# A change to a kernel

A Trainium2 kernel in raw Bass. Each change is traced through the code before it is run; then its result is given, and at the end why.

## The inputs

From the reference program:

~~~python
kernel_name = 'mk_conv_seq_d4_conv_nchw512_r2_6983b7'
~~~

The reference program's inputs, by name, type and shape:

~~~text
x: float32 [8, 256, 32, 32]
L0_conv_w_proj: float32 [256, 768]
L0_conv_b_proj: float32 [768]
L0_conv_w_out: float32 [256, 256]
L0_conv_b_out: float32 [256]
L1_conv_gn_w: float32 [256]
L1_conv_gn_b: float32 [256]
L1_conv_wq: float32 [256, 256]
L1_conv_bq: float32 [256]
L1_conv_wk: float32 [256, 256]
L1_conv_bk: float32 [256]
L1_conv_wv: float32 [256, 256]
L1_conv_bv: float32 [256]
L1_conv_wo: float32 [256, 256]
L1_conv_bo: float32 [256]
L2_conv_f_w: float32 [256, 256]
L2_conv_f_b: float32 [256]
L2_conv_g_w: float32 [256, 256]
L2_conv_g_b: float32 [256]
L2_conv_h_w: float32 [256, 256]
L2_conv_h_b: float32 [256]
L2_conv_o_w: float32 [256, 256]
L2_conv_o_b: float32 [256]
L3_conv_w_qk: float32 [256, 256]
L3_conv_b_qk: float32 [256]
L3_conv_w_v: float32 [256, 256]
L3_conv_b_v: float32 [256]
L3_conv_mix_weight: float32 [2, 32]
L3_conv_w_out: float32 [256, 256]
L3_conv_bn_weight: float32 [256]
L3_conv_bn_bias: float32 [256]
~~~

## The kernel

This version passes the check below. Parts that the changes do not touch are left out, as marked.

~~~python
from contextlib import ExitStack
import concourse.bass as bass
from concourse import mybir
F32 = mybir.dt.float32
F32R = mybir.dt.float32r
ALU = mybir.AluOpType
ACT = mybir.ActivationFunctionType
X = mybir.AxisListType.X
P = 128
B = 8
C = 256
N = 1024
CT = C // P
NT = N // P
HALF = N // 2
HEADS = 8
D = C // HEADS
G = P // D
NG = HEADS // G
IMAX = 96
NMAX = 2 * NT
K0 = IMAX + NMAX
HT = NT // 2
SEG = D // HT
UNITS = [(g, half) for g in range(NG) for half in range(2)]
SUMMED = 6
POOL_BOTH = (1, 2, 4)
DEPTH = 4
SLOTS = 3
WIN = 16
POOLED = 16
N2 = POOLED * POOLED
def adder(g, half, jt, pair):
    if jt == 0 or jt >= SUMMED:
        return None
    if (g, half) == UNITS[-1]:
        return "vector"
    return "pool" if pair == 0 or jt in POOL_BOTH else "vector"
def next_unit(g, half):
    k = UNITS.index((g, half)) + 1
    return UNITS[k] if k < len(UNITS) else None
# ... lines 42 to 47 stand in the diff
    return g, h, HT * half + t
def tensor_steps():
    s = [("qk0", t, g) for g in range(NG) for t in range(2)]
    for k in range(G * HT):
        s += [("v0", k // 3 - 1)] if k in (3, 6, 9, 12) else []
        s += [("s0", *rows_of(UNITS[0], k))]
# ... lines 54 to 62 stand in the diff
        s += [("pv0", *u, NT - 1), ("m0", *next_unit(*u)), ("den0", *u)] if next_unit(*u) else (
            [("den0", *u), ("pv0", *u, NT - 1)])
    s += [("ex0", *UNITS[-1]), ("out0", 1)]
    for layer in (1, 2):
# ... lines 67 to 74 left out
        s += [("pv", layer, NT - 2)]
        s += [("den", layer, 1), ("pv", layer, NT - 1)]
    s += [("kt", 0), ("kt", 1), ("qv",), ("mt",), ("g",), ("smt", 0), ("smt", 1), ("z", 0), ("z", 1)]
    return s
def scalar_steps():
# ... lines 80 to 88 stand in the diff
        s += [("std", layer)] + [("norm_hi", layer, k, ct) for k in range(2) for ct in range(CT)]
        s += [("qk_hi", layer, t, ct) for t in range(2) for ct in range(CT)]
        s += [("v_hi", 1, 0)] if layer == 1 else []
# ... lines 92 to 98 left out
    s += [("kt_exp", 0), ("x_hi", 0), ("x_hi", 1), ("kt_exp", 1), ("mix_exp",), ("smt_hi", 0), ("g_hi", 0), ("g_hi", 1)]
    s += [("smt_hi", 1), ("z_kept", 0), ("z_kept", 1)]
    return s
# ... lines 102 to 108 stand in the diff
            s += [("rec0", *last), ("rows0", *last)] if last and jt == 0 else []
            s += [("res", *last)] if last and jt == 2 else []
            s += [("x1", 0, ct) for ct in range(CT)] if u == UNITS[-1] and jt == 5 else []
# ... lines 112 to 121 stand in the diff
    for layer in (1, 2):
        s += [("mv", layer, 0), ("mv", layer, 1)]
        s += [("gn_dev",), ("gn",)] if layer == 1 else []
# ... lines 125 to 147 left out
    s += [("win_sum", 1), ("win_rec", 1), ("sm", 1)]
    s += [("mix", k) for k in range(4)] + [("mix_sum",), ("mix_rec",), ("mix_pi",)]
    s += [("smt_lo", 0), ("g_lo", 0), ("g_lo", 1), ("smt_lo", 1)]
# ... lines 151 to 158 stand in the diff
    def __init__(self, names):
        assert len(set(names)) == len(names)
        self.names, self.count, self.place = names, len(names), {n: k + 1 for k, n in enumerate(names)}
    def at(self, b, *name):
        return (b + 1) * self.count + self.place[name]
    def before(self, b, *name):
        return b * self.count + self.place[name]
    def start(self):
        self.todo = list(self.names)
# ... lines 168 to 178 stand in the diff
        "qk": ("vector", "qk_lo", *rest), "s": ("vector", "max", *rest), "v": ("vector", "v_lo", *rest),
# ... lines 180 to 186 stand in the diff
                    L3_bn_w, L3_bn_b, out):
# ... lines 188 to 201 stand in the diff
    w3f_dram = nc.dram_tensor("w3f_scratch", (P, CT, 2 * C), F32, kind="Internal").ap()
    wo3_dram = nc.dram_tensor("wo3_scratch", (P, CT, C), F32, kind="Internal").ap()
    x3_dram = nc.dram_tensor("x3_scratch", (B, P, CT, N), F32, kind="Internal").ap()
    with ExitStack() as ctx:
# ... lines 206 to 234 left out
        mask8 = sb("mask8", [NMAX, NT])
# ... lines 236 to 244 left out
        raw = sb("raw", [P, N])
# ... lines 246 to 254 left out
        side, rows0, fin_side = shared["side"], shared["rows0"], shared["fin_side"]
# ... lines 256 to 259 left out
        stage, p0, qk_r, fin_qk = (shared[n] for n in ("stage", "p0", "qk_r", "fin_qk"))
# ... lines 261 to 272 left out
        fin_rest, stack = shared["fin_rest"], shared["stack"]
        fin = [(v[:, 0], v[:, 1]) for v in (fin_side, fin_qk[:, 1], fin_split, fin_qk[:, 0],
                                            fin_rest[:, 0], fin_rest[:, 1], fin_rest[:, 2])]
        fin.append((zbuf[:], act[:]))
# ... lines 277 to 284 stand in the diff
        maxima = small[:, 0:G * NT]
        negmax = small[:, 32:32 + G * NMAX].rearrange("p (h s t) -> p h s t", h=G, s=2)
        stats = small[:, 96:120].rearrange("p (t k s) -> p t k s", t=CT, k=2)
        mv = small[:, 120:124].rearrange("p (t s) -> p t s", t=CT)
        mh = sb("mh", [P, G, NT], F32R)
# ... lines 290 to 295 left out
        weights_in = [sem(f"weights_in{k}") for k in range(13)]; vectors_in = sem("vectors_in"); consts_made = sem("consts_made")
        setup_tensor = sem("setup_tensor"); setup_scalar = sem("setup_scalar"); setup_vector = sem("setup_vector")
        tensor_done = sem("tensor_done"); scalar_done = sem("scalar_done")
        vector_done = sem("vector_done"); pool_done = sem("pool_done")
        w3_kept = sem("w3_kept"); w3_back = sem("w3_back")
        x_loaded = sem("x_loaded"); act_loaded = sem("act_loaded")
        stacked = [[sem(f"stacked{g}{h}") for h in range(G)] for g in range(NG)]
# ... lines 303 to 307 left out
        U = CT * C
# ... lines 309 to 311 left out
        def _(sp):
            sp.dma_start(stage[:, 0:3 * U].rearrange("p (t n) -> p t n", t=CT),
                         L0_w_proj.rearrange("(t p) n -> p t n", p=P)).then_inc(weights_in[0], 16)
# ... lines 315 to 386 left out
        def _(pool):
# ... lines 388 to 413 left out
            pe.memset(win_r[:, 0:1], 1.0).then_inc(pool_done, gps.count)
            with pool.Fori(0, B) as b:
                gps.start()
                for u in UNITS:
                    for jt in range(1, SUMMED):
# ... lines 419 to 425 stand in the diff
                                if adder(*u, jt - 1, pair) == "pool":
                                    pool.wait_ge(pool_done, gps.at(b, "add0", *u, jt - 1, pair))
                                else:
                                    pool.wait_ge(vector_done, vector.at(b, "add0", *u, jt - 1, pair))
                            total = acc0[:, u[1], pair, :]
# ... lines 431 to 436 stand in the diff
                for k in range(10):
                    half, part = divmod(k, 5)
                    if part == 0:
                        pool.wait_ge(vector_done, vector.at(b, "x", 2, half, 1))
                        y = slice(half * POOLED, (half + 1) * POOLED)
                        rows = slice(half * POOLED // 2, (half + 1) * POOLED // 2)
                        below = slice(max(rows.start, 1), rows.stop)
                        above = slice(below.start - 1, below.stop - 1)
                    if k:
                        pool.wait_ge(pool_done, gps.at(b, "pool", k - 1, CT - 1))
                    for ct in range(CT):
# ... lines 448 to 454 left out
                        pe.tensor_tensor(o, i0, i1, op).then_inc(pool_done, gps.one("pool", k, ct))
# ... lines 456 to 458 left out
                pe.tensor_tensor(w, w, win_r[:, 0:w4].rearrange("p (w a) -> p w a", a=1).broadcast_to((P, w4, WIN)),
                                 ALU.mult).then_inc(pool_done, gps.one("sm", 0))
                assert not gps.todo
        @block.scalar
        def _(act_e):
            sc = nc.scalar
# ... lines 465 to 471 stand in the diff
                for s in range(3):
                    sc.activation(w0h[:, ct, s, :].rearrange("p (h d) -> p h d", h=HEADS), w0[:, ct, s], ID
                                  ).then_inc(setup_scalar, 1)
            act_e.wait_ge(weights_in[1], 16)
            sc.activation(wo0h[:].rearrange("p t n -> p (t n)"), stage[:, 3 * U:4 * U], ID).then_inc(setup_scalar, 1)
            act_e.wait_ge(consts_made, 16)
            sc.activation(ones_r[:], ones[:], ID).then_inc(setup_scalar, 1)
            sc.activation(max_in[:], raw[:], ID).then_inc(setup_scalar, 1)
            flat = lambda w: w[:].rearrange("p t n -> p (t n)")
            for k, dst in enumerate((flat(wqk[1, "q", "h"]), flat(wqk[1, "k", "h"]), acc0[:, 0, 0, 0:U],
                                     flat(wqk[2, "q", "h"]), flat(wqk[2, "k", "h"]), acc0[:, 0, 1, 0:U],
                                     flat(w3h), None, flat(wo3))):
                act_e.wait_ge(setup_tensor, k + 1)
                src = tile[k % SLOTS][:, 0:U]
                src3 = src.rearrange("p (t n) -> p t n", t=CT)
                if k == 7:
                    sc.activation(w3f[:, :, C:], src3, ID).then_inc(setup_scalar, 1)
                else:
                    sc.activation(dst, src, ID).then_inc(setup_scalar, 1)
                if k == 6:
                    sc.activation(w3f[:, :, 0:C], src3, ID).then_inc(setup_scalar, 1)
            for k in range(2):
                act_e.wait_ge(setup_tensor, 10 + k)
                sc.activation(flat(wqk[1 + k, "v", "h"]), tile[k][:, 0:U], ID).then_inc(setup_scalar, 1)
            act_e.wait_ge(vectors_in, 16 * NVEC)
            sc.activation(b3_parts[:], b3row[:, 0:C], ID).then_inc(setup_scalar, 1)
            act_e.wait_ge(x_loaded, 16)
            act_e.wait_ge(setup_tensor, 12)
            for ct in range(CT):
                sc.activation(xh[:, ct, :], x_in[:, ct, :], ID).then_inc(setup_scalar, 1)
            sc.activation(pairs[:, 46:47], ones[:, 0:1], ID).then_inc(scalar_done, scalar.count)
            with act_e.Fori(0, B) as b:
                scalar.start()
                def qk0_hi(t, g):
                    sc.activation(qk_r[:, t, 0, g, :], tile_wait(b, "qk0", t, g), ID, bias=col(("bq0", "bk0")[t], g)
# ... lines 507 to 510 left out
                act_e.wait_ge(vector_done, vector.before(b, "x_lo", 1))
                for k in range(4):
                    sc.activation(v0[:, 2 * k:2 * k + 2, :].rearrange("p t n -> p (t n)"), tile_wait(b, "v0", k)[:, 0:HALF],
                                  ID).then_inc(scalar_done, scalar.one("v0_kept", k))
                def summed(u, jt, pair):
                    if jt >= SUMMED:
                        act_e.wait_ge(tensor_done, tensor.at(b, "den0", *u))
                    elif adder(*u, max(jt, 1), pair) == "pool":
# ... lines 519 to 551 stand in the diff
                res_hi(*UNITS[-1])
                for layer in (1, 2):
                    act_e.wait_ge(vector_done, vector.at(b, "var", layer))
                    sc.activation(y2, veps, ACT.Sqrt).then_inc(scalar_done, scalar.one("std", layer))
                    act_e.wait_ge(vector_done, vector.at(b, "shift", layer))
# ... lines 557 to 561 left out
                    for t in range(2):
                        for ct in range(CT):
                            sc.activation(qk_r[:, t, 0, ct, :], tile_wait(b, "qk", layer, t, ct), ID,
                                          bias=col(f"b{'qk'[t]}{layer}", ct)
                                          ).then_inc(scalar_done, scalar.one("qk_hi", layer, t, ct))
                    def v_hi(l, k):
                        sc.activation(vh[:, 4 * k:4 * k + 4, :].rearrange("p t n -> p (t n)"),
                                      tile_wait(b, "v", l, k), ID).then_inc(scalar_done, scalar.one("v_hi", l, k))
                    def feat_hi(k):
                        dst = side[:, 0] if layer == 1 else xh
                        for ct in range(CT):
                            act_e.wait_ge(vector_done, vector.at(b, "x", layer, k, ct))
# ... lines 574 to 579 left out
                    sc.activation(pairs[:, 46:47], ones[:, 0:1], ACT.Exp).then_inc(scalar_done, scalar.one("exp_table", layer))
                    def pv_out(half):
                        act_e.wait_ge(tensor_done, tensor.at(b, "pv", layer, 4 * half + 3))
                        if half:
                            act_e.wait_ge(vector_done, vector.at(b, "x", layer, 0, 1))
                        sc.activation(raw[:], pv[:], ID).then_inc(scalar_done, scalar.one("pv_out", layer, half))
                    scale = float(C) ** -0.5 if layer == 1 else 1.0
                    for n in range(NT):
                        if n >= 2:
                            act_e.wait_ge(tensor_done, tensor.at(b, "pv", layer, n - 2))
# ... lines 590 to 593 left out
                        scores = tile_wait(b, "st", layer, n)
# ... lines 595 to 630 left out
            act_e.wait_ge(bn_steps, 3)
            sc.activation(y2, veps, ACT.Sqrt).then_inc(bn_steps, 1)
            act_e.wait_ge(bn_steps, 11)
            for b in FIN_ORDER:
                if b < B - 1:
                    act_e.wait_ge(bn_in[b], 32)
                z = fin[b][0]
                for ct in range(CT):
                    sc.activation(z[:, ct, :], z[:, ct, :], ID, bias=col("bnshift", ct),
                                  scale=col("bnscale", ct)).then_inc(bn_scaled, 1)
        @block.vector
        def _(dve):
            ve = nc.vector
            TT, STT, TS = ve.tensor_tensor, ve.scalar_tensor_tensor, ve.tensor_scalar
# ... lines 645 to 648 left out
            for ct in range(CT):
                for s in range(3):
                    v = lambda w: w[:, ct, s, :].rearrange("p (h d) -> p h d", h=HEADS)
                    TT(v(w0l), w0[:, ct, s], f(v(w0h)), ALU.subtract).then_inc(setup_vector, 1)
            TT(flat(wo0l), stage[:, 3 * U:4 * U], f(flat(wo0h)), ALU.subtract).then_inc(setup_vector, 1)
            for k, hi, lo in ((0, wqk[1, "q", "h"], wqk[1, "q", "l"]), (1, wqk[1, "k", "h"], wqk[1, "k", "l"]),
# ... lines 655 to 657 left out
                TT(flat(lo), tile[k % SLOTS][:, 0:U], f(flat(hi)), ALU.subtract).then_inc(setup_vector, 1)
            for k in range(2):
                dve.wait_ge(setup_scalar, 20 + k)
                TT(flat(wqk[1 + k, "v", "l"]), tile[k][:, 0:U], f(flat(wqk[1 + k, "v", "h"])), ALU.subtract
                   ).then_inc(setup_vector, 1)
            dve.wait_ge(setup_tensor, 12)
# ... lines 664 to 669 stand in the diff
                    TS(v(dst), v(heads_mask), mixcol[:, src:src + 1], None, ALU.mult).then_inc(setup_vector, 1)
            TT(gn_rest[:], ident[:], gn_avg[:], ALU.subtract).then_inc(setup_vector, 1)
# ... lines 672 to 684 stand in the diff
                TT(xl[:, ct, :], x_in[:, ct, :], f(xh[:, ct, :]), ALU.subtract).then_inc(setup_vector, 1)
            ve.memset(small[:], 0.0)
            ve.memset(pairs[:, 47:48], 1.0).then_inc(vector_done, vector.count)
            with dve.Fori(0, B) as b:
                vector.start()
                def own(*step):
                    dve.wait_ge(vector_done, vector.at(b, *step))
                def tile_wait(*name):
                    dve.wait_ge(tensor_done, tensor.at(b, *name))
                    return tile[slot(*name)]
                def scalar_wait(*step):
                    dve.wait_ge(scalar_done, scalar.at(b, *step))
                def qk0_lo(t, g):
                    scalar_wait("qk0_hi", t, g)
                    STT(qk_r[:, t, 1, g, :], tile[slot("qk0", t, g)][:], col(("bq0", "bk0")[t], g),
                        f(qk_r[:, t, 0, g, :]), ALU.add, ALU.subtract).then_inc(vector_done, vector.one("qk0_lo", t, g))
                def max0(g, h, it):
                    t = tile_wait("s0", g, h, it)
                    ve.tensor_reduce(maxima[:, h * NT + it:h * NT + it + 1], t[:], X, ALU.max
                                     ).then_inc(vector_done, vector.one("max0", g, h, it))
                def negate(key, heads, ts, last):
# ... lines 706 to 708 left out
                    TS(hi, m3, -1.0, None, ALU.mult).then_inc(vector_done, vector.one("neg_hi", *key))
                    own("neg_hi", *key)
                    ve.tensor_copy(negmax[:, 0:heads, 0, ts], f(hi)).then_inc(vector_done, vector.one("neg_copy", *key))
                    STT(negmax[:, 0:heads, 1, ts], m3, -1.0, f(hi), ALU.mult, ALU.subtract
                        ).then_inc(vector_done, vector.one("neg_lo", *key))
                def spread(dst, src, ts):
                    n = ts.stop - ts.start
                    return TT(dst.rearrange("p (t n) -> p t n", t=n),
# ... lines 717 to 723 stand in the diff
                        if adder(*u, jt - 1, pair) == "vector":
                            own("add0", *u, jt - 1, pair)
                        else:
                            dve.wait_ge(pool_done, gps.at(b, "add0", *u, jt - 1, pair))
                    total = acc0[:, u[1], pair, :]
                    first = p0[:, 0, pair, :] if jt == 1 else total
                    TT(total, first, p0[:, jt % DEPTH, pair, :], ALU.add
                       ).then_inc(vector_done, vector.one("add0", *u, jt, pair))
                def max_rows(g, half):
# ... lines 733 to 739 stand in the diff
                    den = tile_wait("den0", *u)
                    ve.reciprocal(rec0[:], den[:, 0:P]).then_inc(vector_done, vector.one("rec0", *u))
                    own("rec0", *u)
                    TT(rows0[:], rec0[:].rearrange("p (a n) -> p a n", a=1).broadcast_to((P, HT, P)),
                       seg_own[:].rearrange("p (t a) -> p t a", a=1).broadcast_to((P, HT, P)), ALU.mult
                       ).then_inc(vector_done, vector.one("rows0", *u))
                def normalise0(u):
                    scalar_wait("pv0_out", *u)
                    ex = tile_wait("ex0", *u)
                    s = slice(u[1] * HALF, (u[1] + 1) * HALF)
                    TT(raw[:, s], raw[:, s], ex[:, 0:HALF], ALU.mult).then_inc(vector_done, vector.one("res", *u))
# ... lines 751 to 765 stand in the diff
                        ve.bn_stats(stats[:, ct, k, :], act[:, ct, k * HALF:(k + 1) * HALF]
                                    ).then_inc(vector_done, vector.one("stat", layer, k, ct))
                def aggregate(layer):
# ... lines 769 to 772 left out
                for g in range(NG):
                    for t in range(2):
                        if g == 0 and t == 1:
                            dve.wait_ge(z_stored, 16 * b)
                            dve.wait_ge(x3_stored, 16 * b)
                            dve.wait_ge(pool_done, gps.before(b, "pool", 9, CT - 1))
# ... lines 779 to 782 left out
                for u in UNITS:
                    last, following = last_unit(*u), next_unit(*u)
                    for jt in range(NT):
# ... lines 786 to 789 left out
                        if not following and jt == 5:
                            x1(0)
                        for pair in range(2):
                            if following:
# ... lines 794 to 801 stand in the diff
                statistics(1, 0)
                inverse0(UNITS[-1])
                normalise0(UNITS[-1])
                res_lo(*UNITS[-1])
# ... lines 806 to 808 left out
                for layer in (1, 2):
# ... lines 810 to 823 left out
                    if layer == 1:
                        t = tile_wait("gn")
# ... lines 826 to 829 left out
                        TS(veps, t[:, 4:6], 1e-6, None, ALU.add).then_inc(vector_done, vector.one("var", 1))
                        mean = t[:, 0:2]
                    else:
                        TS(veps, mv[:, :, 1], 1e-5, None, ALU.add).then_inc(vector_done, vector.one("var", 2))
# ... lines 834 to 904 left out
                    def add(n):
# ... lines 906 to 909 left out
                        first = p12[:, 0, :] if n % 4 == 1 else acc[:]
# ... lines 911 to 1030 left out
        def _(pe):
            mm = nc.tensor.matmul
            halves = [slice(0, HALF), slice(HALF, N)]
# ... lines 1034 to 1043 left out
            for k in range(9):
                if k >= SLOTS:
                    pe.wait_ge(setup_scalar, 10 + k - SLOTS)
                    pe.wait_ge(setup_vector, (8, 9, 9, 10, 11, 11)[k - SLOTS])
                pe.wait_ge(weights_in[2 + k], 16)
# ... lines 1049 to 1055 left out
            pe.wait_ge(setup_vector, 12)
            pe.wait_ge(vectors_in, 16 * NVEC)
            for k in range(2):
                pe.wait_ge(weights_in[11 + k], 16)
                wv = stage[:, (13 + k) * U:(14 + k) * U].rearrange("p (t n) -> p t n", t=CT)
                wo = acc0[:, 0, k, 0:U].rearrange("p (t n) -> p t n", t=CT)
# ... lines 1062 to 1066 left out
            for k in range(2):
                wo = acc0[:, 0, k, 0:U].rearrange("p (t n) -> p t n", t=CT)
                for ot in range(CT):
# ... lines 1070 to 1075 stand in the diff
            mm(tile[0][:, 0:P], ones[:], ident[:], start=True, stop=True).then_inc(tensor_done, tensor.count)
            with pe.Fori(0, B) as b:
                tensor.start()
                def scalar_wait(*step):
                    pe.wait_ge(scalar_done, scalar.at(b, *step))
# ... lines 1081 to 1089 stand in the diff
                    for s in halves:
                        ins = three(o[:, s], [[w[:, kt_, t, g * P:(g + 1) * P] for kt_ in kts] for w in (w0h, w0l)],
                                    [[v[:, kt_, s] for kt_ in kts] for v in (xh, xl)])
                    ins.then_inc(tensor_done, tensor.one("qk0", t, g))
                def s0(g, h, it):
                    if it == 0 or it == HT:
                        pe.wait_ge(stacked[g][h], 48 * b + 48)
                    o = free("s0", g, h, it)
                    for s in halves:
                        ins = mm(o[:, s], stack[0:IMAX, 0, g, h, it * P:(it + 1) * P], stack[0:IMAX, 1, g, h, s],
                                 start=True, stop=True)
                    ins.then_inc(tensor_done, tensor.one("s0", g, h, it))
                def m0(g, half):
# ... lines 1103 to 1124 stand in the diff
                        ins = mm(pv[D * h:D * h + D, halves[half]], v0[:, jt, g * P + D * h:g * P + D * h + D],
                                 p0[:, jt % DEPTH, h // 2, halves[h % 2]], start=jt == 0, stop=jt == NT - 1)
                    ins.then_inc(tensor_done, tensor.one("pv0", g, half, jt))
                def den0(g, half):
                    for pair in range(2):
                        if adder(g, half, SUMMED - 1, pair) == "pool":
                            pe.wait_ge(pool_done, gps.at(b, "add0", g, half, SUMMED - 1, pair))
                        else:
                            vector_wait("add0", g, half, SUMMED - 1, pair)
# ... lines 1134 to 1140 stand in the diff
                            for h in range(G):
                                i = (h % 2) * HALF + t * P
                                ins = mm(o[D * h:D * h + D, 0:P], seg, src[:, h // 2, i:i + P],
                                         start=t == 0 and jt == SUMMED - 1, stop=t == HT - 1 and jt == NT - 1)
                    ins.then_inc(tensor_done, tensor.one("den0", g, half))
                def ex0(g, half):
                    o = free("ex0", g, half)
                    vector_wait("rows0", g, half)
                    mm(o[:, 0:HALF], heads_mask[:], rows0[:], start=True, stop=True
                       ).then_inc(tensor_done, tensor.one("ex0", g, half))
                def out0(k):
                    o = free("out0", k)
                    for g, part_w, part in ((0, 0, 0), (0, 1, 0), (0, 0, 1), (1, 0, 0), (1, 1, 0), (1, 0, 1)):
                        if (g, part_w) == (1, 0):
# ... lines 1155 to 1161 stand in the diff
                                     stop=(g, part) == (1, 1))
                    ins.then_inc(tensor_done, tensor.one("out0", k))
                pe.wait_ge(scalar_done, scalar.before(b, "x_hi", CT - 1))
                pe.wait_ge(vector_done, vector.before(b, "x_lo", CT - 1))
# ... lines 1166 to 1175 left out
                for k in range(G * HT):
                    if k in (3, 6, 9, 12):
                        v0_tile(k // 3 - 1)
                    s0(*rows_of(UNITS[0], k))
                m0(*UNITS[0])
# ... lines 1181 to 1190 stand in the diff
                            ex0(*last)
                        if not following and jt == 4:
                            out0(0)
                    if following:
# ... lines 1195 to 1202 left out
                for layer in (1, 2):
                    if layer == 1:
                        vector_wait("mv", 1, 1)
# ... lines 1206 to 1210 left out
                        vector_wait("gn")
                        mm(o[:, 4:6], gn_avg[:], gsq, start=False, stop=True
                           ).then_inc(tensor_done, tensor.one("pv_groups"))
                    def v_tile(k):
                        if layer == 2 and k == 1:
                            vector_wait("feat_lo", 2, 1, CT - 1)
# ... lines 1217 to 1253 left out
                    def scores(n):
# ... lines 1255 to 1265 left out
                    def values(n):
# ... lines 1267 to 1273 left out
                        for q in range(2):
                            j = 2 * jp + q
                            for ct in range(CT):
                                ins = three(pv[:, halves[ct]], [[v[:, j, ct * P:(ct + 1) * P]] for v in (vh, vl)],
                                            [[p[:, n % 2, halves[q]]] for p in (ph, pl)],
                                            first=jp == 0 and q == 0, last=jp == 3 and q == 1)
                        ins.then_inc(tensor_done, tensor.one("pv", layer, n))
# ... lines 1281 to 1384 left out
~~~

## The check

Each version is built for the chip and then run in the instruction-level simulator with its race detector on. The run must end, and the outputs must be finite and agree with the reference within bounds. A version can fail by a data race, a semaphore race, a deadlock, NaN or inf, wrong values, a read of memory that it has not written, or a refusal by the build. The simulator fills memory that was never written with NaN and refuses most reads of bytes that still belong to an earlier tile. The race detector takes semaphore waits and drains, with what follows from them, as order. Queue order serves between TensorE's matmuls and transposes, except in the row-tile case below; on another engine it does not order a compute instruction's write after an earlier compute instruction's read, whatever the distance. It also counts as data races, when nothing orders them, two engines on one PSUM bank and 32-partition quadrant, reads included; two matmuls from different row tiles of one tiling mode into one bank and quadrant; and two Pool instructions in which different Q7 cores both read or both write the same 16 partitions, the cores being counted from each operand's start partition. A wait on an engine's compute instruction covers its earlier compute instructions. Most reads of SBUF or PSUM bytes last written under another tensor's name are refused, padding included.

## Change 1, to the kernel above

~~~diff
--- before.py
+++ after.py
@@ -42,6 +42,17 @@
 def last_unit(g, half):
     k = UNITS.index((g, half))
     return UNITS[k - 1] if k else None
+def score_tiles(g, half):
+    return 2 if (g, half) == UNITS[-1] else G
+def heads_of(g, half, k):
+    n = G // score_tiles(g, half)
+    return range(n * k, n * k + n)
+def exp_of(g, half, jt, pair):
+    return ("exp0", g, half, jt, score_tiles(g, half) // 2 * (pair + 1) - 1)
+def key_tile(g, half):
+    if next_unit(g, half):
+        return ("s0", 0), ("st0", 0), ("st0", 1), ("s0", 1), ("st0", 2), ("st0", 3)
+    return ("st0", 0), ("st0", 1)
 def rows_of(unit, k):
     g, half = unit
     h, t = divmod(k, HT)
@@ -54,9 +65,8 @@
     s += [("m0", 0, 0)]
     for u in UNITS:
         for jt in range(NT):
-            for pair in range(2):
-                s += [("st0", *u, jt, pair)]
-                s += [("s0", *rows_of(next_unit(*u), 2 * jt + pair))] if next_unit(*u) else []
+            for kind, k in key_tile(*u):
+                s += [("st0", *u, jt, k)] if kind == "st0" else [("s0", *rows_of(next_unit(*u), 2 * jt + k))]
             s += [("pv0", *u, jt - 1)] if jt else []
             s += [("ex0", *last_unit(*u))] if last_unit(*u) and jt == 1 else []
             s += [("out0", 0)] if u == UNITS[-1] and jt == 4 else []
@@ -80,9 +90,10 @@
     s = [("qk0_hi", t, g) for g in range(NG) for t in range(2)]
     s += [("v0_kept", k) for k in range(4)]
     for u in UNITS:
+        s += [("pv0_out", *last_unit(*u))] if last_unit(*u) else []
+        s += [("max_cols", *u, t) for t in range(HT)]
         for jt in range(NT):
-            s += [("pv0_out", *last_unit(*u))] if last_unit(*u) and jt == 0 else []
-            s += [("exp0", *u, jt, pair) for pair in range(2)]
+            s += [("exp0", *u, jt, k) for k in range(score_tiles(*u))]
             s += [("res_hi", *last_unit(*u))] if last_unit(*u) and jt == 2 else []
     s += [("pv0_out", *UNITS[-1]), ("res_hi", *UNITS[-1])]
     for layer in (1, 2):
@@ -102,7 +113,7 @@
 def vector_steps():
     s = [("qk0_lo", t, g) for g in range(NG) for t in range(2)]
     s += [("max0", *rows_of(UNITS[0], k)) for k in range(G * HT)]
-    s += [(n, 0, 0) for n in ("neg_hi", "neg_copy", "neg_lo")] + [("max_rows", 0, 0, h) for h in range(G)]
+    s += [(n, 0, 0) for n in ("neg_hi", "neg_copy", "neg_lo")] + [("max_rows", 0, 0, h) for h in range(G // 2)]
     for u in UNITS:
         last, following = last_unit(*u), next_unit(*u)
         for jt in range(NT):
@@ -112,10 +123,9 @@
             for pair in range(2):
                 s += [("max0", *rows_of(following, 2 * jt + pair))] if following else []
                 s += [("add0", *u, jt - 1, pair)] if jt and adder(*u, jt - 1, pair) == "vector" else []
-            s += [("res_lo", *last)] if last and jt == 3 else []
         if following:
             s += [(n, *following) for n in ("neg_hi", "neg_copy", "neg_lo")]
-            s += [("max_rows", *following, h) for h in range(G)]
+            s += [("max_rows", *following, h) for h in range(G // 2)]
     s += [("stat", 1, 0, ct) for ct in range(CT)]
     s += [(n, *UNITS[-1]) for n in ("rec0", "rows0", "res", "res_lo")]
     s += [("x1", 1, ct) for ct in range(CT)] + [("stat", 1, 1, ct) for ct in range(CT)]
@@ -151,8 +161,11 @@
     s += [("z_stat", ct, k) for ct in range(CT) for k in range(2)]
     return s
 def pool_steps():
-    s = [("add0", *u, jt, pair) for u in UNITS for jt in range(NT) for pair in range(2)
-         if adder(*u, jt, pair) == "pool"]
+    s = []
+    for u in UNITS:
+        for jt in range(1, SUMMED):
+            s += [("add0", *u, jt, pair) for pair in range(2) if adder(*u, jt, pair) == "pool"]
+            s += [("res_lo", *last_unit(*u))] if last_unit(*u) and jt == 1 else []
     s += [("pool", k, ct) for k in range(10) for ct in range(CT)] + [("sm", 0)]
     return s
 class Steps:
@@ -168,11 +181,13 @@
     def one(self, *name):
         assert self.todo.pop(0) == name, name
         return 1
-def last_reader(name):
+def last_readers(name):
     kind, rest = name[0], name[1:]
-    return {
+    if kind == "m0":
+        return ("vector", "max_rows", *rest, G // 2 - 1), ("scalar", "max_cols", *rest, HT - 1)
+    return ({
         "qk0": ("vector", "qk0_lo", *rest), "v0": ("scalar", "v0_kept", *rest),
-        "s0": ("vector", "max0", *rest), "m0": ("vector", "max_rows", *rest, G - 1),
+        "s0": ("vector", "max0", *rest),
         "st0": ("scalar", "exp0", *rest), "den0": ("vector", "rec0", *rest),
         "ex0": ("vector", "res", *rest), "out0": ("vector", "x1", *rest, CT - 1),
         "gn": ("vector", "offset", 1),
@@ -180,7 +195,7 @@
         "m": ("vector", "max_in", *rest), "st": ("scalar", "exp" if rest[-1:] != (NT - 1,) else "exp_hi", *rest), "den": ("vector", "out", *rest),
         "kt": ("vector", "kt_sub", *rest), "qv": ("vector", "qv_in"), "mt": ("vector", "kbar"),
         "g": ("vector", "g_lo", CT - 1), "smt": ("vector", "smt_lo", *rest), "z": ("scalar", "z_kept", *rest),
-    }[kind]
+    }[kind],)
 def conv_seq_kernel(nc, x, L0_w_proj, L0_b_proj, L0_w_out, L0_b_out, L1_gn_w, L1_gn_b, L1_wq, L1_bq,
                     L1_wk, L1_bk, L1_wv, L1_bv, L1_wo, L1_bo, L2_f_w, L2_f_b, L2_g_w, L2_g_b, L2_h_w,
                     L2_h_b, L2_o_w, L2_o_b, L3_w_qk, L3_b_qk, L3_w_v, L3_b_v, L3_mix, L3_w_out,
@@ -188,14 +203,42 @@
     tensor, scalar, vector, gps = (Steps(f()) for f in (tensor_steps, scalar_steps, vector_steps, pool_steps))
     tiles = [n for n in tensor.names if not n[0].startswith("pv")]
     place = {n: k for k, n in enumerate(tiles)}
+    home, rings = {}, {"whole": 0, "rows": 0, "scores": 0}
+    for n in tiles:
+        kind, unit, looped = n[0], n[1:3], False
+        if kind in ("st0", "den0"):
+            looped = unit != UNITS[-1]
+        elif kind == "s0":
+            looped = n[3] // HT + n[1] > 0
+        elif kind == "m0":
+            looped = unit != UNITS[0]
+        elif kind == "ex0":
+            looped = next_unit(*unit) not in (None, UNITS[-1])
+        ring = ("scores" if kind == "st0" else "rows") if looped else "whole"
+        if ring == "scores":
+            home[n] = ((2, 0), (2, 1), (3, 1 - n[2]))[rings[ring] % 3]
+        else:
+            home[n] = (rings[ring] % (2 if ring == "rows" else SLOTS), None)
+        rings[ring] += 1
     def slot(*name):
-        return place[name] % SLOTS
-    def leaver(b, *name):
-        k = place[name]
-        former = tiles[k - SLOTS] if k >= SLOTS else [n for n in tiles if slot(*n) == k][-1]
-        engine, *step = last_reader(former)
-        steps = {"scalar": scalar, "vector": vector}[engine]
-        return engine, (steps.at if k >= SLOTS else steps.before)(b, *step)
+        assert home[name][1] is None
+        return home[name][0]
+    def banks(name):
+        k, half = home[name]
+        return [(k, q) for q in range(2) if half in (None, q)]
+    def leavers(b, *name):
+        k, found = place[name], {}
+        for bank in banks(name):
+            users = [n for n in tiles[k + 1:] + tiles[:k] if bank in banks(n)]
+            if bank[0] == SLOTS:
+                users = [n for n in tiles[:k] if bank in banks(n) and n[1:3] == name[1:3]]
+            for engine, *step in last_readers(users[-1]) if users else ():
+                steps = {"scalar": scalar, "vector": vector}[engine]
+                now = place[users[-1]] < k
+                found[engine] = max(found.get(engine, (False, 0, None)), (now, steps.place[tuple(step)], tuple(step)))
+        return [(engine, ({"scalar": scalar, "vector": vector}[engine].at if now
+                          else {"scalar": scalar, "vector": vector}[engine].before)(b, *step))
+                for engine, (now, _, step) in found.items()]
     x_v = x.rearrange("b (t p) h w -> b p t (h w)", p=P)
     out_v = out.rearrange("b (t p) h w -> b p t (h w)", p=P)
     z_dram = nc.dram_tensor("z_scratch", (B, P, CT, N), F32, kind="Internal").ap()
@@ -277,8 +320,12 @@
         FIN_ORDER = [B - 1, *range(B - 1)]
         tile = [ctx.enter_context(nc.psum_tensor(f"tile{k}", [P, N], F32)) for k in range(SLOTS)]
         pv = ctx.enter_context(nc.psum_tensor("pv", [P, N], F32))
+        def where(*name):
+            k, half = home[name]
+            t = (*tile, pv)[k]
+            return t[:] if half is None else t[:, half * HALF:(half + 1) * HALF]
         names = ["bq0", "bk0", "bv0", "bo0", "gnw", "gnb", "bq1", "bk1", "bv1", "bo1", "bq2", "bk2",
-                 "bv2", "bo2", "b3", "bnw", "bnb", "bvo1", "bvo2", "scale", "shift", "bnscale", "bnshift"]
+                 "bv2", "bo2", "b3", "bnw", "bnb", "bvo0", "bvo1", "bvo2", "scale", "shift", "bnscale", "bnshift"]
         def col(name, ct=None):
             k = 2 * names.index(name)
             return cols[:, k:k + 2] if ct is None else cols[:, k + ct:k + ct + 1]
@@ -419,7 +466,7 @@
                         for pair in range(2):
                             if adder(*u, jt, pair) != "pool":
                                 continue
-                            pool.wait_ge(scalar_done, scalar.at(b, "exp0", *u, jt, pair))
+                            pool.wait_ge(scalar_done, scalar.at(b, *exp_of(*u, jt, pair)))
                             if u[0] == 1 and jt == 1:
                                 pool.wait_ge(tensor_done, tensor.at(b, "den0", 0, u[1]))
                             if jt > 1:
@@ -431,6 +478,12 @@
                             first = p0[:, 0, pair, :] if jt == 1 else total
                             pe.tensor_tensor(total, first, p0[:, jt % DEPTH, pair, :], ALU.add
                                              ).then_inc(pool_done, gps.one("add0", *u, jt, pair))
+                        if jt == 1 and last_unit(*u):
+                            g, half = last_unit(*u)
+                            cols_ = slice(half * HALF, (half + 1) * HALF)
+                            pool.wait_ge(scalar_done, scalar.at(b, "res_hi", g, half))
+                            pe.tensor_tensor(side[:, 1, g, cols_], raw[:, cols_], side[:, 0, g, cols_].bitcast(F32),
+                                             ALU.subtract).then_inc(pool_done, gps.one("res_lo", g, half))
                 a5 = act[:].rearrange("p t (y c s) -> p t y c s", y=2 * POOLED, s=2)
                 r5 = row_sum[:].rearrange("p t (y s) c -> p t y s c", s=2)
                 x4 = xp[:].rearrange("p t (y c) -> p t y c", y=POOLED)
@@ -465,7 +518,7 @@
             ID = ACT.Identity
             def tile_wait(b, *name):
                 act_e.wait_ge(tensor_done, tensor.at(b, *name))
-                return tile[slot(*name)][:]
+                return where(*name)
             act_e.wait_ge(weights_in[0], 16)
             w0 = stage[:, 0:3 * U].rearrange("p (t h s d) -> p t s h d", t=CT, h=HEADS, s=3)
             for ct in range(CT):
@@ -519,33 +572,43 @@
                         act_e.wait_ge(pool_done, gps.at(b, "add0", *u, max(jt, 1), pair))
                     else:
                         act_e.wait_ge(vector_done, vector.at(b, "add0", *u, max(jt, 1), pair))
-                def exp0(u, jt, pair):
+                def exp0(u, jt, k):
                     former = (u, jt - DEPTH) if jt >= DEPTH else (last_unit(*u), jt + NT - DEPTH)
-                    if former[0]:
+                    heads = heads_of(*u, k)
+                    pair = heads[0] // 2
+                    if former[0] and heads[0] % 2 == 0:
                         act_e.wait_ge(tensor_done, tensor.at(b, "pv0", *former[0], former[1]))
                         summed(*former, pair)
-                    sc.activation(p0[:, jt % DEPTH, pair, :], tile_wait(b, "st0", *u, jt, pair), ACT.Exp,
-                                  scale=float(D) ** -0.5).then_inc(scalar_done, scalar.one("exp0", *u, jt, pair))
+                    first = heads[0] % 2 * HALF
+                    sc.activation(p0[:, jt % DEPTH, pair, first:first + len(heads) * HALF], tile_wait(b, "st0", *u, jt, k),
+                                  ACT.Exp, scale=float(D) ** -0.5).then_inc(scalar_done, scalar.one("exp0", *u, jt, k))
+                def max_cols(g, half):
+                    m = tile_wait(b, "m0", g, half)[0:NMAX, HALF:HALF + G // 2 * P].rearrange("p (h n) -> p h n", n=P)
+                    for t in range(HT):
+                        it = HT * half + t
+                        sc.activation(stack[IMAX:K0, 0, g, G // 2:G, it * P:(it + 1) * P], m, ID, scale=mask8[:, it:it + 1]
+                                      ).then_inc(scalar_done, scalar.one("max_cols", g, half, t))
                 def pv0_out(g, half):
                     act_e.wait_ge(tensor_done, tensor.at(b, "pv0", g, half, NT - 1))
                     if g == 1:
-                        act_e.wait_ge(vector_done, vector.at(b, "res_lo", 0, half))
+                        act_e.wait_ge(pool_done, gps.at(b, "res_lo", 0, half))
                     s = slice(half * HALF, (half + 1) * HALF)
                     sc.activation(raw[:, s], pv[:, s], ID).then_inc(scalar_done, scalar.one("pv0_out", g, half))
                 def res_hi(g, half):
                     act_e.wait_ge(vector_done, vector.at(b, "res", g, half))
                     s = slice(half * HALF, (half + 1) * HALF)
-                    sc.activation(side[:, 0, g, s], raw[:, s], ID, bias=col("bv0", g)
+                    sc.activation(side[:, 0, g, s], raw[:, s], ID
                                   ).then_inc(scalar_done, scalar.one("res_hi", g, half))
                 for s in stacked[0] + stacked[1]:
                     act_e.wait_ge(s, 48 * b + 48)
                 for u in UNITS:
                     last = last_unit(*u)
+                    if last:
+                        pv0_out(*last)
+                    max_cols(*u)
                     for jt in range(NT):
-                        if last and jt == 0:
-                            pv0_out(*last)
-                        for pair in range(2):
-                            exp0(u, jt, pair)
+                        for k in range(score_tiles(*u)):
+                            exp0(u, jt, k)
                         if last and jt == 2:
                             res_hi(*last)
                 pv0_out(*UNITS[-1])
@@ -664,6 +727,7 @@
             dve.wait_ge(vectors_in, 16 * NVEC)
             for k in range(2):
                 TT(col(f"bvo{k + 1}"), pv[:, 2 * k:2 * k + 2], col(f"bo{k + 1}"), ALU.add).then_inc(setup_vector, 1)
+            TT(col("bvo0"), pv[:, 4:6], col("bo0"), ALU.add).then_inc(setup_vector, 1)
             for m in range(2):
                 for dst, src in ((mix_own, m), (mix_other, 1 - m)):
                     v = lambda w: w[:].rearrange("p (h m e) -> p m h e", h=G, m=2)[:, m]
@@ -672,13 +736,13 @@
             first_rows = ident[:].rearrange("p (h t e) -> p h t e", h=G, e=SEG)[:, :, :, 0]
             TT(seg_own[:], first_rows[:, 0], first_rows[:, 1], ALU.add).then_inc(setup_vector, 1)
             for h in range(2, G):
-                dve.wait_ge(setup_vector, 20 + h)
+                dve.wait_ge(setup_vector, 21 + h)
                 TT(seg_own[:], seg_own[:], first_rows[:, h], ALU.add).then_inc(setup_vector, 1)
             TT(mask8[:], ident[0:NMAX, 0:NT], ident[0:NMAX, NT:NMAX], ALU.add).then_inc(setup_vector, 1)
             dve.wait_ge(setup_scalar, 22)
             TT(tmp[:, 0:C], b3row[:, 0:C], f(b3_parts[:]), ALU.subtract).then_inc(setup_vector, 1)
             TS(acc[:, 0:C], f(b3_parts[:]), ident[:, 0:1], None, ALU.mult).then_inc(setup_vector, 1)
-            dve.wait_ge(setup_vector, 27)
+            dve.wait_ge(setup_vector, 28)
             STT(b3_parts[:], tmp[:, 0:C], ident[:, D:D + 1], acc[:, 0:C], ALU.mult, ALU.add).then_inc(setup_vector, 1)
             for ct in range(CT):
                 dve.wait_ge(setup_scalar, 23 + ct)
@@ -717,7 +781,7 @@
                               src.rearrange("p (a n) -> p a n", a=1).broadcast_to((NMAX, n, P)),
                               mask8[:, ts].rearrange("p (t a) -> p t a", a=1).broadcast_to((NMAX, n, P)), ALU.mult)
                 def add0(u, jt, pair):
-                    scalar_wait("exp0", *u, jt, pair)
+                    scalar_wait(*exp_of(*u, jt, pair))
                     if u[0] == 1 and jt == 1:
                         dve.wait_ge(tensor_done, tensor.at(b, "den0", 0, u[1]))
                     if jt > 1:
@@ -733,7 +797,7 @@
                     ts = slice(half * HT, (half + 1) * HT)
                     negate((g, half), G, ts, ("max0", *rows_of((g, half), G * HT - 1)))
                     t = tile_wait("m0", g, half)
-                    for h in range(G):
+                    for h in range(G // 2):
                         spread(stack[IMAX:K0, 0, g, h, half * HALF:(half + 1) * HALF], t[0:NMAX, h * P:(h + 1) * P], ts
                                ).then_inc(vector_done, vector.one("max_rows", g, half, h))
                 def inverse0(u):
@@ -751,15 +815,15 @@
                 def res_lo(g, half):
                     scalar_wait("res_hi", g, half)
                     s = slice(half * HALF, (half + 1) * HALF)
-                    STT(side[:, 1, g, s], raw[:, s], col("bv0", g), f(side[:, 0, g, s]), ALU.add, ALU.subtract
-                        ).then_inc(vector_done, vector.one("res_lo", g, half))
+                    TT(side[:, 1, g, s], raw[:, s], f(side[:, 0, g, s]), ALU.subtract
+                       ).then_inc(vector_done, vector.one("res_lo", g, half))
                 def x1(k):
                     if k == 0:
                         dve.wait_ge(act_loaded, 16 * b + 16)
                     t = tile_wait("out0", k)
                     for ct in range(CT):
                         a = act[:, ct, k * HALF:(k + 1) * HALF]
-                        STT(a, t[:, ct * HALF:(ct + 1) * HALF], col("bo0", ct), a, ALU.add, ALU.add
+                        STT(a, t[:, ct * HALF:(ct + 1) * HALF], col("bvo0", ct), a, ALU.add, ALU.add
                             ).then_inc(vector_done, vector.one("x1", k, ct))
                 def statistics(layer, k):
                     for ct in range(CT):
@@ -794,8 +858,6 @@
                                 max0(*rows_of(following, 2 * jt + pair))
                             if jt and adder(*u, jt - 1, pair) == "vector":
                                 add0(u, jt - 1, pair)
-                        if last and jt == 3:
-                            res_lo(*last)
                     if following:
                         max_rows(*following)
                 own("x1", 0, CT - 1)
@@ -1070,6 +1132,12 @@
                     for et in range(CT):
                         ins = mm(pv[:, 2 * k + ot:2 * k + ot + 1], wo[:, et, ot * P:(ot + 1) * P],
                                  col(f"bv{k + 1}", et), start=et == 0, stop=et == CT - 1)
+            pe.wait_ge(weights_in[1], 16)
+            wo = stage[:, 3 * U:4 * U].rearrange("p (t n) -> p t n", t=CT)
+            for ot in range(CT):
+                for et in range(CT):
+                    ins = mm(pv[:, 4 + ot:5 + ot], wo[:, et, ot * P:(ot + 1) * P], col("bv0", et),
+                             start=et == 0, stop=et == CT - 1)
             ins.then_inc(setup_tensor, 1)
             pe.wait_ge(scalar_done, scalar.count)
             pe.wait_ge(vector_done, vector.count)
@@ -1081,9 +1149,9 @@
                 def vector_wait(*step):
                     pe.wait_ge(vector_done, vector.at(b, *step))
                 def free(*name):
-                    engine, count = leaver(b, *name)
-                    pe.wait_ge(scalar_done if engine == "scalar" else vector_done, count)
-                    return tile[slot(*name)]
+                    for engine, count in leavers(b, *name):
+                        pe.wait_ge(scalar_done if engine == "scalar" else vector_done, count)
+                    return where(*name)
                 kts = range(CT)
                 def qk0(t, g):
                     o = free("qk0", t, g)
@@ -1103,22 +1171,26 @@
                     vector_wait("neg_lo", g, half)
                     o = free("m0", g, half)
                     for h in range(G):
-                        ins = nc.tensor.transpose(o[0:NMAX, h * P:(h + 1) * P],
+                        i = h // 2 * HALF + h % 2 * P
+                        ins = nc.tensor.transpose(o[0:NMAX, i:i + P],
                                                   negmax[:, h].rearrange("p s t -> p (s t)"), ident[:])
                     ins.then_inc(tensor_done, tensor.one("m0", g, half))
-                def st0(g, half, jt, pair):
-                    if g == 0 and half == 0 and jt == 0 and pair == 0:
+                def st0(g, half, jt, k):
+                    if g == 0 and half == 0 and jt == 0 and k == 0:
                         pe.wait_ge(key_ones_in, 16 * b + 16)
-                    o = free("st0", g, half, jt, pair)
-                    for k in range(2):
-                        h = 2 * pair + k
-                        if jt == 0:
+                    if home["st0", g, half, jt, k][0] == SLOTS and jt == 0 and last_unit(g, half):
+                        scalar_wait("pv0_out", *last_unit(g, half))
+                    o = free("st0", g, half, jt, k)
+                    for q, h in enumerate(heads_of(g, half, k)):
+                        if jt == 0 and h < G // 2:
                             vector_wait("max_rows", g, half, h)
-                        ins = mm(o[:, halves[k]], stack[0:K0, 1, g, h, jt * P:(jt + 1) * P],
+                        elif jt == 0 and h == G // 2:
+                            scalar_wait("max_cols", g, half, HT - 1)
+                        ins = mm(o[:, halves[q]], stack[0:K0, 1, g, h, jt * P:(jt + 1) * P],
                                  stack[0:K0, 0, g, h, halves[half]], start=True, stop=True)
-                    ins.then_inc(tensor_done, tensor.one("st0", g, half, jt, pair))
+                    ins.then_inc(tensor_done, tensor.one("st0", g, half, jt, k))
                 def pv0(g, half, jt):
-                    scalar_wait("exp0", g, half, jt, 1)
+                    scalar_wait(*exp_of(g, half, jt, 1))
                     if jt == 0 and g == 1:
                         scalar_wait("pv0_out", 0, half)
                     for h in range(G):
@@ -1134,7 +1206,7 @@
                     o = free("den0", g, half)
                     for jt in range(SUMMED - 1, NT):
                         if jt >= SUMMED:
-                            scalar_wait("exp0", g, half, jt, 1)
+                            scalar_wait(*exp_of(g, half, jt, 1))
                         src = acc0[:, half] if jt < SUMMED else p0[:, jt % DEPTH]
                         for t in range(HT):
                             seg = segment[:, D - SEG - SEG * t:2 * D - SEG - SEG * t]
@@ -1155,7 +1227,10 @@
                             if part == 0:
                                 scalar_wait("res_hi", 1, k)
                             else:
-                                vector_wait("res_lo", 1, k)
+                                if k == 0:
+                                    pe.wait_ge(pool_done, gps.at(b, "res_lo", 1, 0))
+                                else:
+                                    vector_wait("res_lo", 1, k)
                         for ct in range(CT):
                             ins = mm(o[:, halves[ct]], (wo0h, wo0l)[part_w][:, g, ct * P:(ct + 1) * P],
                                      side[:, part, g, halves[k]], start=(g, part_w, part) == (0, 0, 0),
@@ -1181,10 +1256,11 @@
                 for u in UNITS:
                     last, following = last_unit(*u), next_unit(*u)
                     for jt in range(NT):
-                        for pair in range(2):
-                            st0(*u, jt, pair)
-                            if following:
-                                s0(*rows_of(following, 2 * jt + pair))
+                        for kind, k in key_tile(*u):
+                            if kind == "st0":
+                                st0(*u, jt, k)
+                            else:
+                                s0(*rows_of(following, 2 * jt + k))
                         if jt:
                             pv0(*u, jt - 1)
                         if last and jt == 1:
~~~

### Trace

**1. Hunks in order.**
- Helpers `score_tiles`, `heads_of`, `exp_of`, `key_tile`: one head per score tile, except in unit (1,1).
- `tensor_steps`: order s0, st0, st0, s0, st0, st0 per jt, in units with a following one.
- `scalar_steps`: `pv0_out` (where there is a last unit), then four `max_cols`, lead each unit.
- `vector_steps`: `max_rows` for two heads; `res_lo` leaves the loop.
- `pool_steps`: `res_lo` after the jt=1 adds; `pool_done`.
- `last_readers`: m0 gains a Scalar reader.
- `home`, `banks`, `leavers`: rings over `tile[0..2]` and `pv` halves.
- `where`; column `bvo0` in `names`.
- Pool: `exp_of` wait; `res_lo` on `raw`, `side`.
- Scalar: `tile_wait`, `exp0` into `p0`, `max_cols` into `stack`, `pv0_out`, `res_hi` without bias.
- Vector setup: `bvo0` from `pv[:, 4:6]`; `setup_vector` constants plus one.
- Vector loop: `add0`, `max_rows`, `res_lo`, `x1`.
- Tensor setup: matmuls into `pv[:, 4:6]`.
- Tensor loop: `free`, `m0`, `st0`, `pv0`, `den0`, `out0`, unit loop.

**2. Rings.** UNITS = (0,0),(0,1),(1,0),(1,1), HALF=512, so each half is one 2 KiB bank. `s0` has n=("s0",g,h,it), so `n[3]//HT + n[1] > 0` is false only for unit (0,0). Whole ring: qk0 indices 0–3, twenty s0/v0 tiles 4–23, m0(0,0) index 24, slot 0. Scores ring: 96 tiles; (0,0) starts at 0, (0,1) at 32 (mod 3 = 2), (1,0) at 64 (mod 3 = 1). Rows ring alternates `tile[0]`, `tile[1]`. `slot` is called only for qk0, s0, m0, den0, ex0, out0 and later kinds, all with half None; its assert holds.

**3. Does a score tile in `pv` clash with the accumulator?** Home `(3, 1 - n[2])` is the half opposite to `pv[..., halves[half]]`.
- (0,0) uses pv half 1 at indices 2, 5, …, 29. The first has no wait from `leavers` (users empty). Earlier readers: setup reads (covered by the `vector.count` wait) and the previous batch's `sc.activation(raw[:], pv[:])`, which precedes `x_hi` on Scalar; TensorE waits `scalar.before(b, "x_hi", CT - 1)`. Any later use of `pv` lies in lines left out.
- (0,1), jt=0, k=0, index 32, lands in pv half 0, which holds pv0(0,0). `scalar_wait("pv0_out", *last_unit)` closes it. jt=0, k=3 (index 35) waits exp0(0,1,0,0) through `users`.
- (1,0): index 65 is jt=0, k=1, pv half 1; it waits `pv0_out(0,1)`.

The reverse: pv0(0,1,0) writes half 1 after exp0(0,0,7,1) read index 29; its wait on exp0(0,1,0,3) covers that earlier Scalar instruction. pv0(1,0,0) and pv0(1,1,0) are covered alike. Each st0 has `start=True`, and the Trainium skill, "PSUM — Partial Sum Buffer", limits that clear to the one bank, so the open pv0 group keeps its bits.

**4. m0 read by two engines.** `i = h // 2 * HALF + h % 2 * P` gives 0, 128, 512, 640. Vector reads `t[0:NMAX, h*P:(h+1)*P]`, h=0,1: columns 0–255, first bank. Scalar reads `HALF:HALF+256`, second bank. No shared bank. The successor waits on both: after m0(0,0) in slot 0, s0(0,0,4) takes rows index 0, slot 0, and `leavers` returns `max_rows(0,0,1)` and `max_cols(0,0,3)`. After m0(0,1) (rows 16, slot 0) come den0(0,0) in slot 1 and s0(1,0,0) in slot 0 with the same pair of waits.

**5. Slot reuse and cycles, unit (0,1).** Rows: 18 s0 slot 0, 19 s0 slot 1 (waits rec0(0,0)), 20, 21, then ex0(0,0) at 22, slot 0, waiting max0 of 20; 23 slot 1; 24 slot 0 waits `res`. Vector order: rec0, rows0, max0 18, 19, 20, 21, `res` at the head of jt=2. `res` needs ex0 (end of TensorE jt=1) and `pv0_out`, first in Scalar's unit. Scalar `res_hi` follows exp0 of jt=2, whose st0 tiles need only max0 and exp0. Pool `res_lo` waits `res_hi`; add0(u,2) follows and gates exp0 at jt=6 via `summed`, which is later than `res_hi`. At a unit's head: s0 waits `max_cols`, which waits `pv0_out` and m0; pv0(last,7) and m0 are both issued before that s0. No cycle forms.

**6. Last unit.** ex0(1,0) has `next_unit` = UNITS[-1], so it is whole. Whole index 25: st0(1,1,0,0) slot 1; last user den0(1,0) (rows: 17+1+16+1+1+1+16+1 puts m0(1,1) at 52, slot 0, den0 at 53, slot 1), so it waits rec0(1,0). Index 26, slot 2: banks last used by indices 93 and 94, max taken: exp0(1,0,7,2). Index 27, slot 0: waits both m0(1,1) readers. rec0(1,0) follows `max_rows(1,1)` on Vector and needs only den0.

**7. `p0` and `exp0`.** k=1: heads[0]=1, pair 0, `first`=512, no pv0 or `summed` wait of its own; k=0 just before on the same queue waited pv0 and `summed` for the whole pair, and those waits precede k=1. `exp_of`: 4//2·(pair+1)−1 = 1, 3; last unit 0, 1. These are the final writers of each pair.

**8. `max_cols` into `stack`.** Out `[16, 2, 128]` at partitions 96–111, input `[16, 2, 128]`; values m·mask8[:, it] equal `spread`'s block t. Scalar waits all `stacked` semaphores before the unit loop; s0 reads rows 0–95 only. Previous batch's st0 readers precede m0 on TensorE, which `tile_wait` covers. Legality: input and pointer scale start at partition 0, output at 96, ScalarE reads PSUM. The Trainium skill does not say whether ScalarE's input and output may start in different quadrants. `mask8` is written in Vector setup; TensorE waits `vector.count` before m0, and a wait covers earlier Vector instructions. st0 waits `max_cols(…,3)` at h=2, before h=3.

**9. Pool `res_lo`.** Operands are SBUF, 128 partitions from 0. It reads `raw` after `res_hi`, itself after `res`. Overwrites of `raw`: `pv0_out(1,half)` waits `gps res_lo(0,half)`; after res_lo(1,0), `out0(0)` waits it, and later TensorE-dependent writers follow. `out0` reads side[:,1,0,·]: den0(1,0), earlier on TensorE, waits for Pool's add0(1,0,5,0), which follows res_lo (0,0) and (0,1) on Pool and so covers both; k=1 follows on the same queue. Does `side` still have earlier readers? `res_hi` reuses the same group and columns of part 0, ordered after this batch's TensorE chain; the aliasing in `shared` is left out. `out0(0)` at jt=4 needs res_lo(1,0), which needs exp0(1,1,2): already issued.

**10. Bias folding.** out = Wo0ᵀ(attn + bv0) + bo0, so `bvo0` = Wo0ᵀ·bv0 + bo0, with `stage[:, 3U:4U]` in the layout of `wo0h`. Printed later loads use 13U and up; the rest is left out. Groups run one after another in bank 0: ot=0 start, accumulate; ot=1 start clears bits only, columns 0–4 keep their data. `then_inc(setup_tensor, 1)` moves to the last matmul, count still 12. `names` grows to 23, needing 46 columns; the width of `cols` is left out. `pairs[:, 46:47]` is a different name.

**11. `setup_vector` counts.** 6 + 1 + 4 (8, 9, 10, 11 in TensorE's list, lines partly left out) + 2 would give 13, but TensorE waits 12 before the v tiles, so the middle loop has five entries: 12, then 14. bvo 16, bvo0 17, mix 21, gn_rest 22, first `seg_own` 23 = 21+2; then 24 = 21+3; 25, mask8 26, tmp 27, acc 28. Both new constants match.

**12. Weighing.** No printed line yields a race, cycle or wrong value. The riskiest new access is st0 writing into `pv` at a unit's first key tile, closed by `scalar_wait("pv0_out", *last_unit(g, half))`. Open remain the width of `cols` and the partition-shifted activation in `max_cols`, both pointing to a build refusal if they fail. The forecast is a pass.

Verdict before the run: it passes the check (chance of passing: 66 in 100).

### Result

The version passed the check. It also gave the right result on a Trainium2 chip.

## Why change 1 passed

A near version failed with a data race:

~~~text
PsumBankConflict: PSUM bank conflict (core 0): Activation READ(tile0) and the earlier DVE READ(tile0) both use PSUM bank 0, partitions 0-31, and nothing orders them: the earlier instruction is DVE instruction #58 and engine Activation is only synchronized with DVE instructions through #56.
Prior Instruction I-1935 : DVE TensorTensor out=[dt.float32r@stack_set+1573888:[[16384, 16], [1, 512]]] in=[dt.float32@tile0_set+128:[[1024, 16], [0, 4], [1, 128]], dt.float32@mask8_set:[[8, 16], [1, 4], [0, 128]]] op=AluOpType.mult  update:S[vector_done]++1
[cut]
~~~

From that version to this one:

~~~diff
--- before.py
+++ after.py
@@ -584,5 +584,5 @@
                                   ACT.Exp, scale=float(D) ** -0.5).then_inc(scalar_done, scalar.one("exp0", *u, jt, k))
                 def max_cols(g, half):
-                    m = tile_wait(b, "m0", g, half)[0:NMAX, G // 2 * P:G * P].rearrange("p (h n) -> p h n", n=P)
+                    m = tile_wait(b, "m0", g, half)[0:NMAX, HALF:HALF + G // 2 * P].rearrange("p (h n) -> p h n", n=P)
                     for t in range(HT):
                         it = HT * half + t
@@ -1172,5 +1172,6 @@
                     o = free("m0", g, half)
                     for h in range(G):
-                        ins = nc.tensor.transpose(o[0:NMAX, h * P:(h + 1) * P],
+                        i = h // 2 * HALF + h % 2 * P
+                        ins = nc.tensor.transpose(o[0:NMAX, i:i + P],
                                                   negmax[:, h].rearrange("p s t -> p (s t)"), ident[:])
                     ins.then_inc(tensor_done, tensor.one("m0", g, half))
~~~

The most fragile place is the `m0` tile, which after the change has two readers on different engines with no wait between them: VectorE in `max_rows` and ScalarE in `max_cols`. The deciding rule, from the message and from the Trainium skill, "PSUM — Partial Sum Buffer": two engines may not touch one bank and 32-partition quadrant unordered, reads against reads included, even at disjoint columns.

The line that keeps it right is `i = h // 2 * HALF + h % 2 * P`. It puts the heads at columns 0, 128, 512, 640. A bank holds 512 fp32 columns, so VectorE reads 0–255 in the tile's first bank, and `HALF:HALF + G // 2 * P` gives ScalarE 512–767 in the second.

The near version wrote at `h * P` and read `G // 2 * P:G * P`, columns 256–511, the same bank as VectorE. The message names I-1935, a DVE multiply of `tile0_set+128` by `mask8_set` into `stack_set`: `spread` for h=1. The line of the Activation read is cut, but the code fixes it as `max_cols`: m0(0,0) sits in `tile[0]`, and every later tile in that slot is written only after `leavers` has waited for `max_rows`. Before the change VectorE alone read `m0`, so `h * P` was safe. The skill page reports wrong reads on trn2 for this pairing; no chip run of the near version is shown.

The trace in hindsight. Step 4 decided it: columns 0, 128, 512, 640, "No shared bank", the place the near version broke.

Step 6 miscounts: its own sum 17+1+16+1+1+1+16+1 is 54, so m0(1,1) is rows index 54 and den0(1,0) is 55, not 52 and 53; the slots, 0 and 1, and the waits are unchanged. Step 10 miscounts too: `names` grows from 23 to 24 entries and needs 48 columns, not 46. Step 5 says too little in "need only max0 and exp0": the last two st0 tiles of jt=2 stand on the TensorE queue behind rows index 24, which waits `res`; `res` does not depend on them, so there is still no cycle. Step 11 holds, though it inferred the fifth entry from left-out lines: the list (8, 9, 9, 10, 11, 11) covers only k = 0 to 5, `pe.wait_ge(setup_vector, 12)` before the v tiles needs one more increment, and from 14 the counts reach `21 + h` and 28. Steps 3, 9 and 10 also leaned on left-out lines.

The build and the chip run settle the width of `cols` and the activation reading from partition 0 and writing at 96.

To carry over. When a change gives a PSUM tile a second reader on another engine without a wait between the two, compute the columns each reads and check that they fall in different 512-column fp32 banks or different quadrants; disjoint columns of one bank still conflict.
